# A change to a kernel

A Trainium2 kernel in raw Bass. Each change is traced through the code before it is run; then its result is given, and at the end why.

## The inputs

From the reference program:

~~~python
kernel_name = 'mk_decoder_preln_d1_seqx_r4_10c95d'
~~~

The reference program's inputs, by name, type and shape:

~~~text
x: float32 [16, 128, 512]
ctx_2048: float32 [16, 128, 512]
L0_attn_wq: float32 [2048, 512]
L0_attn_wk: float32 [2048, 512]
L0_attn_wv: float32 [2048, 512]
L0_attn_wo: float32 [512, 2048]
L0_attn_q_norm_w: float32 [128]
L0_attn_k_norm_w: float32 [128]
L0_attn_rope_cos: float32 [512, 64]
L0_attn_rope_sin: float32 [512, 64]
L0_xattn_w: float32 [512]
L0_xattn_u: float32 [512]
L0_ffn_gate_w: float32 [16, 512]
L0_ffn_w1: float32 [16, 704, 512]
L0_ffn_w2: float32 [16, 512, 352]
L0_ffn_shared_w1: float32 [1408, 512]
L0_ffn_shared_w2: float32 [512, 704]
~~~

## The kernel

This version passes the check below. Parts that the changes do not touch are left out, as marked.

~~~python
from contextlib import ExitStack
import concourse.bass as bass
from concourse import mybir
F32 = mybir.dt.float32
F32R = mybir.dt.float32r
I32 = mybir.dt.int32
ACT = mybir.ActivationFunctionType
ALU = mybir.AluOpType
AX = mybir.AxisListType
P = 128
B, T, D = 16, 128, 512
NH, DH = 16, 128
E, TOPK, I = 16, 6, 352
NE = E + 2
KC = D // P
# ... lines 16 to 20 left out
NBLK = (B * T * TOPK + E * (P - 1)) // P
NTAB = NBLK + 1
DW = D + E
# ... lines 24 to 28 left out
NSTEP_B = NG * B
# ... lines 30 to 33 left out
def wait(eng, sem, count):
    if not isinstance(count, int) or count > 0:
        eng.wait_ge(sem, count)
def build(nc, x, ctxT, weights, qw, kw, cos, sin, wkv_w, wkv_u, gateT, out):
    xT_att = nc.dram_tensor("xT_att", (B, P, 2 * D), F32, kind="Internal").ap()
    xT_ffn = nc.dram_tensor("xT_ffn", (B, P, 2 * D), F32, kind="Internal").ap()
    xg = nc.dram_tensor("xg", (NSTEP_B * P, DW), F32, kind="Internal").ap()
    yg = nc.dram_tensor("yg", (NSTEP_B * P, D), F32, kind="Internal").ap()
    with ExitStack() as ctx:
        def sb(name, shape, dt=F32):
            return ctx.enter_context(nc.sbuf_tensor(name, shape, dt))
        def sem(name):
            return ctx.enter_context(nc.semaphore(name))
        xres = sb("xres", [P, B, D])
        w_hl = [sb("w_hi", [P, 2, WCOLS], F32R), sb("w_lo", [P, 2, WCOLS], F32R)]
        raw = sb("raw", [P, 2, PIECE])
        xT = sb("xT", [P, 2, 2, D], F32R)
        ident = sb("ident", [P, P])
        expo = sb("expo", [P, 4])
        st6 = sb("st6", [P, 2, 2, 6])
        mv = sb("mv", [P, 2, 2, 2])
        rstd = sb("rstd", [P, 2, 2])
        nmean = sb("nmean", [P, 2, 2])
        stage = sb("stage", [P, 2, 2, D], F32R)
        hT = sb("hT", [P, 2, IP], F32R)
        ssq = sb("ssq", [P, 4])
        rr = sb("rr", [P, 4])
        rk = sb("rk", [P, 2, HG])
        rden = sb("rden", [P, HG])
        hold = sb("hold", [P, 32])
        kscale = sb("kscale", [P, HG])
        def seg(name):
            return sb(name, [P, KC * 2, T + 1])
        kS, oS, a2, e2, e2v, pS, qS, wrst = (seg(n) for n in ("kS", "oS", "a2", "e2", "e2v", "pS", "qS", "wrst"))
        dE, aA, vS = (sb(n, [P, KC * 2, T]) for n in ("dE", "aA", "vS"))
        wcol = sb("wcol", [P, KC])
        ucol = sb("ucol", [P, KC])
        gate = sb("gate", [P, KC, E])
        gate_hl = sb("gate_hl", [P, 2, KC, E], F32R)
        lg = sb("lg", [P, B, E])
        mx, sm, rsm, cnt = (sb(n, [P, B]) for n in ("mx", "sm", "rsm", "cnt"))
# ... lines 75 to 77 left out
        qkT = sb_early("qkT", [P, 2, 512], F32R)
        vE = sb_early("vE", [P, 2, 2, HG, 130], F32R)
        pT = sb_early("pT", [P, 2, HG, T], F32R)
        oT = sb_early("oT", [P, 2, HG, T], F32R)
        rope = sb_early("rope", [P, NH * DH])
        mask = sb_early("mask", [P, HG, T])
        xn = sb_early("xn", [P, 2, D])
        def flat(t):
            return t[:, :, :].rearrange("p a b -> p (a b)")
        sq, rot = flat(a2)[:, 0:512], flat(e2)[:, 0:512]
        th, ex, on = flat(e2v)[:, 0:256], flat(pS)[:, 0:256], flat(qS)[:, 0:256]
        cos_in, sin_in = flat(kS)[:, 0:NH * DH // 2], flat(oS)[:, 0:NH * DH // 2]
        blank = flat(aA)[:, 2 * D - DW:2 * D]
        qw_in, kw_in = flat(dE)[:, 0:DH], flat(aA)[:, 0:DH]
        bank = [ctx.enter_context(nc.psum_tensor(f"bank{i}", [P, 512], F32)) for i in range(8)]
        piece_in = [sem("piece_in0"), sem("piece_in1")]
# ... lines 94 to 100 stand in the diff
            if not isinstance(count, int):
                sites.append(sem_)
                dve.tensor_copy(hold[:, len(sites):len(sites) + 1], hold[:, 0:1])
        def ln_stats(dve, k, b, slot, used=0):
            for j in range(2):
                dve.bn_stats(st6[:, slot, j, :], xres[:, b + j, :]).then_inc(stats_done, 1)
            for j in range(2):
                wait_apart(dve, stats_done, 2 * k + j + 1)
                dve.bn_aggr(mv[:, slot, j, :], st6[:, slot, j, :]).then_inc(aggr_done, 1)
            dve.wait_ge(aggr_done, 2 * k + 2)
            wait(dve, ln_done, used)
            dve.tensor_scalar(nmean[:, slot, :], mv[:, slot, :, 0], -1.0, None, ALU.mult).then_inc(mean_done, 1)
            dve.tensor_scalar(rstd[:, slot, :], mv[:, slot, :, 1], LN_EPS, None, ALU.add).then_inc(var_done, 1)
        def ln_pool(pool, k, slot):
            pool.wait_ge(var_done, k + 1)
            pool.tensor_tensor(rstd[:, slot, :], rstd[:, slot, :], expo[:, 0:2], ALU.pow).then_inc(rstd_done, 1)
# ... lines 117 to 119 left out
        def ln_norm(act, k, b, slot, to):
            act.wait_ge(nm_done, k + 1)
            for j in range(2):
                act.activation(to[:, j, 0:D], xres[:, b + j, :], ACT.Identity, bias=nmean[:, slot, j:j + 1],
                               scale=rstd[:, slot, j:j + 1]).then_inc(ln_done, 1)
        def transposes(pe, out, src, done):
            for c in range(KC):
                last = pe.transpose(out[:, c * P:(c + 1) * P], src(c), ident[:, :])
            last.then_inc(done, 1)
        def piece_act(act, even, par, gpar, at):
            act.wait_ge(piece_in[par], 8 * even + 16)
            act.activation(w_hl[0][:, gpar, at], raw[:, par, :], ACT.Copy).then_inc(piece_hi, 1)
# ... lines 132 to 139 left out
        ld_x0, ld_x1, ld_x, ld_c, ld_t, consts = sem("ld_x0"), sem("ld_x1"), sem("ld_x"), sem("ld_c"), sem("ld_t"), sem("consts")
        decay, gate_w = sem("decay"), sem("gate_w")
        xT_in = [sem("xT_in0"), sem("xT_in1")]
        trA, hiA, loA, stA, tabs = sem("trA"), sem("hiA"), sem("loA"), sem("stA"), sem("tabs")
# ... lines 144 to 152 left out
        with nc.Block() as block:
            @block.sync
            def _(sp):
                xt = x.rearrange("b t d -> t b d")
                for at, done in ((slice(0, 2), ld_x0), (slice(2, 4), ld_x1), (slice(4, B), ld_x)):
                    sp.dma_start(xres[:, at, :], xt[:, at, :]).then_inc(done, 16)
# ... lines 159 to 162 left out
                for dst, src in ((wcol[:, :], wkv_w), (ucol[:, :], wkv_u), (flat(gate), gateT)):
# ... lines 164 to 185 left out
            def _(act):
                def step(q, par, front, mid):
                    if mid:
                        for j in range(2):
                            act.wait_ge(trA, 2 * q + j + 1)
                            if j == 0 and not (isinstance(q, int) and q < 2):
                                act.wait_ge(stA, 32 * q - 32)
                            act.activation(staging[par][:, j, 0, :], bank[j][:, :], ACT.Copy).then_inc(hiA, 1)
                    if front:
                        ln_norm(act, q + 1, 2 * q + 2, 0, xn)
                    if mid:
                        for i in range(2):
                            piece_act(act, 2 * q, i, 0, bass.ds((2 * q + i) * PIECE, PIECE))
                normed_pairs(act, step)
                act.wait_ge(ld_c, 48)
                act.activation(gate_hl[:, 0, :, :], gate[:, :, :], ACT.Copy).then_inc(gate_w, 1)
            @block.gpsimd
            def _(pool):
                pool.memset(expo[:, :], -0.5).then_inc(consts, 1)
# ... lines 205 to 216 stand in the diff
                    pool.memset(vE[:, par, 0, :, 128:129].bitcast(F32), 1.0).then_inc(consts, 1)
                    pool.memset(vE[:, par, 0, :, 129:130].bitcast(F32), 0.0).then_inc(consts, 1)
                    pool.memset(vE[:, par, 1, :, 128:130].bitcast(F32), 0.0).then_inc(consts, 1)
                def step(q, par, front, mid):
                    if front:
                        ln_pool(pool, q + 1, 0)
                    if mid:
                        for i in range(2):
                            piece_pool(pool, 2 * q + i, i, 0, bass.ds((2 * q + i) * PIECE, PIECE))
# ... lines 226 to 232 stand in the diff
                            dve.wait_ge((ld_x0, ld_x1)[q + 1], 16)
                        else:
                            dve.wait_ge(ld_x, 16)
                        ln_stats(dve, q + 1, 2 * q + 2, 0, used=2 * q + 2)
                    if mid:
                        for j in range(2):
                            dve.wait_ge(hiA, 2 * q + j + 1)
                            dve.tensor_tensor(staging[par][:, j, 1, :], bank[j][:, :],
                                              staging[par][:, j, 0, :].bitcast(F32), ALU.subtract).then_inc(loA, 1)
                normed_pairs(dve, step)
                dve.memset(flat(wrst), 0.0).then_inc(decay, 1)
                dve.wait_ge(decay, 1)
                dve.wait_ge(ld_c, 48)
                for c in range(KC):
                    seg_c = wrst[:, 2 * c:2 * c + 2, :]
                    dve.tensor_scalar(seg_c, seg_c, wcol[:, c:c + 1], None, ALU.add).then_inc(decay, 1)
                dve.wait_ge(decay, 1 + KC)
                dve.memset(wrst[:, :, 0:1], NEG).then_inc(decay, 1)
                dve.wait_ge(gate_w, 1)
                dve.tensor_tensor(gate_hl[:, 1, :, :], gate[:, :, :], gate_hl[:, 0, :, :].bitcast(F32),
# ... lines 253 to 259 stand in the diff
                            pe.wait_ge(ln_done, 2 * q + j + 3)
                            if mid:
                                pe.wait_ge(hiA, 2 * q + j + 1)
                                pe.wait_ge(loA, 2 * q + j + 1)
                            transposes(pe, bank[j], lambda c: xn[:, j, c * P:(c + 1) * P], trA)
                normed_pairs(pe, step)
        (qk_done, s_done, ot_done, v_done, wo_done, pv_done, t_done, sq_done, th_done, ex_done, oT_hi, p_hi,
         v_hi, qkT_hi, k_out, ss_done, oT_lo, p_lo, v_lo, acc_done, rden_done, on_done, qkT_lo,
         mask_done, ms_done, pw_done, rms_done, rot_done) = (sem(n) for n in (
             "qk_done", "s_done", "ot_done", "v_done", "wo_done", "pv_done", "t_done", "sq_done", "th_done",
             "ex_done", "oT_hi", "p_hi", "v_hi", "qkT_hi", "k_out", "ss_done", "oT_lo", "p_lo", "v_lo",
             "acc_done", "rden_done", "on_done", "qkT_lo", "mask_done", "ms_done", "pw_done",
             "rms_done", "rot_done"))
        S_, OT_, V_, Y_, O_, QT_ = bank[2:8]
        v_in = sem("v_in")
        LN_W, LN_LAST = NQ, 2 * NQ - 1
# ... lines 276 to 292 left out
        with nc.Block() as block:
            @block.sync
            def _(sp):
                def step(s, par, b, first, fw, bw, front, mid, back, tail):
# ... lines 297 to 305 left out
                    if isinstance(s, int) and s == 0:
                        sp.wait_ge(blanked, 1)
                    sp.dma_start(xg[bass.ds(s * P, P), :], blank).then_inc(xg_zero, 16)
                    sp.dma_start(yg[bass.ds(s * P, P), :], blank[:, 0:D]).then_inc(xg_zero, 16)
                attention(sp, step)
                sp.wait_ge(xg_zero, 32 * NSTEP_B)
# ... lines 312 to 382 left out
            def _(act):
                def step(s, par, b, first, fw, bw, front, mid, back, tail):
# ... lines 385 to 388 left out
                    if mid:
                        act.wait_ge(t_done, s)
                        act.activation(qkT[:, 0, :], QT_[:, :], ACT.Copy).then_inc(qkT_hi, 1)
                    if front:
                        act.activation(rot[:, 256:512], bank[par][:, 256:512], ACT.Copy).then_inc(k_out, 1)
                        piece_act(act, s + B - par, par, 1 - fw, bass.ds(b * PIECE, PIECE))
                        act.wait_ge(v_done, s + 1)
                        act.activation(vE[:, par, 0, :, 0:DH], heads(V_[:, 0:256]), ACT.Copy).then_inc(v_hi, 1)
                    if back:
                        act.wait_ge(ot_done, s - 1)
                        act.activation(oT[:, 0, :, :], heads(OT_[:, 0:256]), ACT.Copy).then_inc(oT_hi, 1)
                    if mid:
                        act.wait_ge(s_done, s)
                        act.wait_ge(rms_done, s)
                        for h in range(HG):
                            act.activation(th[:, h * T:(h + 1) * T], S_[:, h * T:(h + 1) * T], ACT.Tanh,
                                           scale=rk[:, 1 - par, h:h + 1]).then_inc(th_done, 1)
                        act.wait_ge(th_done, 2 * s)
                        wait(act, p_lo, s - 1)
                        act.activation(ex, th, ACT.Exp, scale=CAP).then_inc(ex_done, 1)
                        act.wait_ge(mask_done, s)
                        act.activation(pT[:, 0, :, :], heads(ex), ACT.Copy).then_inc(p_hi, 1)
                attention(act, step)
            @block.vector
            def _(dve):
                def step(s, par, b, first, fw, bw, front, mid, back, tail):
# ... lines 415 to 424 left out
                    if front:
                        wait(dve, rms_done, s)
                        dve.wait_ge(ss_done, s + 1)
                        dve.tensor_scalar(rr[:, :], ssq[:, :], 1.0 / DH, RMS_EPS, ALU.mult, ALU.add)\
                            .then_inc(ms_done, 1)
                    if tail:
                        dve.wait_ge(wo_done, s - 2)
                        bb = b - 3 if not isinstance(b, int) else (b - 3) % B
                        dve.tensor_tensor(xres[:, bb, :], xres[:, bb, :], Y_[:, :], ALU.add).then_inc(acc_done, 1)
# ... lines 434 to 441 left out
                    if front:
                        dve.wait_ge(pw_done, s + 1)
                        dve.wait_ge(k_out, s + 1)
                        for h in range(HG):
                            at = first * (HG * DH // B) + h * DH
                            dve.scalar_tensor_tensor(out=rot[:, h * DH:(h + 1) * DH],
                                                     in0=bank[par][:, h * DH:(h + 1) * DH], scalar=rr[:, h:h + 1],
                                                     in1=rope[:, bass.ds(at, DH)], op0=ALU.mult,
# ... lines 450 to 466 left out
                dve.tensor_tensor(cos_in, cos_in, sin_in, ALU.add).then_inc(tabs, 1)
# ... lines 468 to 478 left out
            def _(pool):
                def step(s, par, b, first, fw, bw, front, mid, back, tail):
                    if front:
# ... lines 482 to 486 left out
                        piece_pool(pool, s + B, par, 1 - fw, bass.ds(b * PIECE, PIECE))
# ... lines 488 to 490 left out
                attention(pool, step)
                ln_pool(pool, LN_W, 0)
        early.close()
        xnB = sb("xnB", [P, B, DW])
        pr = xnB[:, :, D:DW]
        tg, a1, hid = sb("tg", [P, I])[:, :], sb("a1", [P, I])[:, :], sb("hid", [P, IP])[:, :]
        tri, ones = flat(e2)[:, D:D + P], flat(e2)[:, D + P:D + 2 * P]
        m8 = flat(e2)[:, D + 2 * P:D + 3 * P].rearrange("p (b n) -> p b n", b=B)
        w_col = flat(e2)[0:1, D + 3 * P:D + 3 * P + NTAB].bitcast(I32)
        cc = sb("cc", [P, 2])
        st_need, by_par = sb("st_need", [1, 2, E], I32), sb("by_par", [1, 2, E])
        slot_i = flat(a2)[:, D + P:D + P + TOPK * B].rearrange("p (k b) -> p k b", k=TOPK).bitcast(I32)
        at_i = sb("at_i", [1, NTAB], I32)
        lim_i, lim_f = sb("lim_i", [P, E], I32), sb("lim_f", [P, E])
        sign = sb("sign", [1, E])
# ... lines 506 to 511 stand in the diff
        order, slot, totT, cumT = (quarter(vS, n) for n in range(4))
        runT, pick0 = quarter(dE, 2), quarter(dE, 3)
        pick = [pick0, gt]
        more = rank
        exp_of, par_of, kept = (
            flat(t)[0:1, NTAB * E // 2:NTAB * E // 2 + NTAB] for t in (kS, oS, pS))
        at_f = flat(a2)[0:1, D:D + NTAB]
        (consW, trK, kT_in, o_scan, d2_done, e2a_done, d_done, emin, amin, a2_done, e2_done, aA_done, dE_done,
         e2v_done, ev_done, pscan, qscan, pm_done, qm_done, num_done, den_done, rec_done, y_done, trY,
         res_done, trX, hiW, loW, stW, lg_done, lg_in) = (
             sem(n) for n in (
                 "consW", "trK", "kT_in", "o_scan", "d2_done", "e2a_done", "d_done", "emin", "amin", "a2_done",
                 "e2_done", "aA_done", "dE_done", "e2v_done", "ev_done", "pscan", "qscan", "pm_done",
                 "qm_done", "num_done", "den_done", "rec_done", "y_done", "trY", "res_done", "trX", "hiW",
                 "loW", "stW", "lg_done", "lg_in"))
        fT_in = [sem("fT_in0"), sem("fT_in1")]
        g_done, u_done, ht_done, yF_done, tg_done, a1_done, hid_done, hT_hi, hT_lo, added, stored = (
            sem(n) for n in ("g_done", "u_done", "ht_done", "yF_done", "tg_done", "a1_done", "hid_done", "hT_hi",
# ... lines 530 to 533 left out
        def first(pe, par, fw, half, out, done):
# ... lines 535 to 541 left out
            last.then_inc(done, 1)
# ... lines 543 to 555 left out
        def gate_out(act, src):
            act.activation(tg, src[:, 0:I], ACT.Tanh, scale=0.5).then_inc(tg_done, 1)
        def hidden_hi(act, src):
            act.activation(hT[:, 0, :], src[:, 0:IP], ACT.Copy).then_inc(hT_hi, 1)
        def hidden_lo(dve, src):
            dve.tensor_tensor(hT[:, 1, :], src[:, 0:IP], hT[:, 0, :].bitcast(F32), ALU.subtract).then_inc(hT_lo, 1)
        def gated(dve, src):
            dve.scalar_tensor_tensor(out=a1, in0=tg, scalar=1.0, in1=src[:, 0:I], op0=ALU.add,
# ... lines 564 to 567 left out
        def add_up(dve, tile, src):
            dve.tensor_tensor(xres[:, tile, :], xres[:, tile, :], src[:, :], ALU.add).then_inc(added, 1)
# ... lines 570 to 584 left out
        with nc.Block() as block:
# ... lines 586 to 612 left out
            def _(pe):
                def step(q, front, mid, back, routed, tail, rest):
# ... lines 615 to 618 left out
                    if back:
                        for j in range(2):
                            pe.wait_ge(ln_done, 2 * call_back(q) + j + 1)
                            transposes(pe, bank[4 + j], lambda c: xnB[:, 2 * q - 2 + j, c * P:(c + 1) * P], trX)
                    if front:
                        for j in range(2):
                            pe.wait_ge(ln_done, 2 * call_front(q) + j + 1)
                            transposes(pe, bank[j], lambda c: xnB[:, 2 * q + 2 + j, c * P:(c + 1) * P], trK)
# ... lines 627 to 668 left out
            def _(act):
                def step(q, front, mid, back, routed, tail, rest):
                    if mid:
                        act.wait_ge(d_done, 4 * q + 4)
                        wait(act, pm_done, q)
                        act.activation(aA[:, :, :], dE[:, :, :], ACT.Relu).then_inc(amin, 1)
                        act.wait_ge(amin, q + 1)
                        act.activation(dE[:, :, :], dE[:, :, :], ACT.Relu, scale=-1.0).then_inc(emin, 1)
# ... lines 677 to 681 left out
                    if mid:
# ... lines 683 to 689 left out
                        act.activation(aA[:, :, :], aA[:, :, :], ACT.Exp, scale=-1.0).then_inc(aA_done, 1)
                        act.wait_ge(emin, q + 1)
                        act.activation(dE[:, :, :], dE[:, :, :], ACT.Exp, scale=-1.0).then_inc(dE_done, 1)
# ... lines 693 to 695 left out
                    if routed:
                        act.wait_ge(lg_done, 2 * q - 2)
                        act.activation(lg[:, :, :].rearrange("p b e -> p (b e)")[:, bass.ds((2 * q - 4) * E, 2 * E)],
                                       bank[6][:, 0:2 * E], ACT.Copy).then_inc(lg_in, 1)
                    if back:
                        ln_norm(act, call_back(q), 2 * q - 2, 1, xnB[:, 2 * q - 2:2 * q, :])
                    if front and mid:
                        ln_norm(act, call_front(q), 2 * q + 2, 0, xnB[:, 2 * q + 2:2 * q + 4, :])
                    if back:
                        for j in range(2):
# ... lines 706 to 708 left out
                            act.activation(stage[:, j, 0, :], bank[4 + j][:, :], ACT.Copy).then_inc(hiW, 1)
                    if front:
                        for j in range(2):
                            act.wait_ge(trK, 2 * q + j + 3)
                            act.activation(cj(kS, j)[:, :, 1:T + 1],
                                           bank[j][:, :].rearrange("p (c t) -> p c t", c=KC),
                                           ACT.Copy).then_inc(kT_in, 1)
                    if tail:
                        for i in range(2):
                            piece_act(act, s + PF, i, 1, bass.ds((s + i) * PIECE, PIECE))
# ... lines 719 to 723 left out
                ln_norm(act, LN_W, 0, 0, xnB[:, 0:2, :])
                mixed_pairs(act, step)
            @block.gpsimd
            def _(pool):
                def step(q, front, mid, back, routed, tail, rest):
# ... lines 729 to 738 left out
                    if mid:
# ... lines 740 to 745 left out
                        pool.tensor_tensor(vS[:, :, :], dE[:, :, :], vS[:, :, :], ALU.mult).then_inc(ev_done, 1)
                        pool.wait_ge(pscan, q + 1)
                        pool.tensor_tensor(pS[:, :, 0:T], pS[:, :, 0:T], aA[:, :, :], ALU.mult).then_inc(pm_done, 1)
                        pool.wait_ge(ev_done, q + 1)
                        pool.wait_ge(pm_done, q + 1)
                        pool.tensor_tensor(pS[:, :, 0:T], pS[:, :, 0:T], vS[:, :, :], ALU.add).then_inc(num_done, 1)
                    if tail:
                        for i in range(2):
                            piece_pool(pool, 2 * q - 4 + i + PF, i, 1, bass.ds((2 * q - 4 + i) * PIECE, PIECE))
                mixed_pairs(pool, step)
            @block.vector
            def _(dve):
# ... lines 758 to 762 left out
                def step(q, front, mid, back, routed, tail, rest):
                    if mid:
                        dve.wait_ge(kT_in, 2 * q + 2)
                        dve.tensor_tensor_scan(flat(oS), flat(wrst), flat(kS), NEG, ALU.add, ALU.max)\
                            .then_inc(o_scan, 1)
                        dve.wait_ge(o_scan, q + 1)
                        for c in range(KC):
                            at = slice(2 * c, 2 * c + 2)
                            dve.scalar_tensor_tensor(out=dE[:, at, :], in0=kS[:, at, 1:T + 1],
                                                     scalar=ucol[:, c:c + 1], in1=oS[:, at, 0:T], op0=ALU.add,
# ... lines 773 to 777 left out
                    if back:
                        for j in range(2):
                            dve.wait_ge(trY, 2 * q + j - 1)
                            dve.tensor_tensor(xres[:, 2 * q + j - 2, :], xres[:, 2 * q + j - 2, :],
                                              bank[j][:, :], ALU.add).then_inc(res_done, 1)
# ... lines 783 to 792 left out
                    if mid:
                        dve.wait_ge(a2_done, KC * q + KC)
                        dve.wait_ge(e2_done, q + 1)
                        dve.tensor_tensor_scan(flat(qS), flat(a2), flat(e2), 0.0, ALU.mult, ALU.add)\
# ... lines 797 to 799 left out
                        dve.tensor_tensor(qS[:, :, 0:T], qS[:, :, 0:T], aA[:, :, :], ALU.mult).then_inc(qm_done, 1)
                        dve.wait_ge(dE_done, q + 1)
                        dve.wait_ge(qm_done, q + 1)
                        dve.tensor_tensor(qS[:, :, 0:T], qS[:, :, 0:T], dE[:, :, :], ALU.add).then_inc(den_done, 1)
                        dve.wait_ge(e2v_done, q + 1)
                        dve.tensor_tensor_scan(flat(pS), flat(a2), flat(e2v), 0.0, ALU.mult, ALU.add)\
# ... lines 806 to 809 left out
                    if mid:
                        dve.wait_ge(den_done, q + 1)
                        dve.reciprocal(qS[:, :, 0:T], qS[:, :, 0:T]).then_inc(rec_done, 1)
# ... lines 813 to 823 left out
                        hidden_lo(dve, G0_)
                    if back:
                        for j in range(2):
                            dve.wait_ge(hiW, 2 * q + j - 1)
                            dve.tensor_tensor(stage[:, j, 1, :], bank[4 + j][:, :], stage[:, j, 0, :].bitcast(F32),
                                              ALU.subtract).then_inc(loW, 1)
                    if mid:
                        dve.wait_ge(rec_done, q + 1)
                        dve.wait_ge(num_done, q + 1)
                        dve.tensor_tensor(vS[:, :, :], pS[:, :, 0:T], qS[:, :, 0:T], ALU.mult).then_inc(y_done, 1)
                mixed_pairs(dve, step)
        lgs_done, ex16, routed_op, selg_done = sem("lgs_done"), sem("ex16"), sem("routed_op"), sem("selg_done")
        tables, sums_done, place, pick_done, picked, tab, table_out = (
            sem(n) for n in ("tables", "sums_done", "place", "pick_done", "picked", "tab", "table_out"))
        lo_dve, w_ready, w_hi_pool = sem("lo_dve"), sem("w_ready"), sem("w_hi_pool")
        scattered = [sem(f"scattered{i}") for i in range(4)]
# ... lines 840 to 848 stand in the diff
            over = lambda t: t.unsqueeze(2).to_broadcast([P, B, E])
            dve.memset(flat(run), 1.0).then_inc(routed_op, 1)
            dve.reduce_max(mx[:, :], lg[:, :, :], AX.X).then_inc(routed_op, 1)
            dve.wait_ge(routed_op, 1)
            dve.memset(run[:, :, 0:1], 0.0).then_inc(routed_op, 1)
            dve.wait_ge(routed_op, 2)
            dve.tensor_tensor(lg[:, :, :], lg[:, :, :], over(mx[:, :]), ALU.subtract).then_inc(lgs_done, 1)
            dve.wait_ge(ex16, 1)
            dve.reduce_sum(sm[:, :], pr[:, :, :], AX.X).then_inc(routed_op, 1)
            dve.wait_ge(routed_op, 4)
            dve.reciprocal(rsm[:, :], sm[:, :]).then_inc(routed_op, 1)
            dve.wait_ge(routed_op, 5)
            dve.tensor_tensor(pr[:, :, :], pr[:, :, :], over(rsm[:, :]), ALU.mult).then_inc(routed_op, 1)
            dve.wait_ge(routed_op, 6)
            for b in range(B):
                dve.max(m8[:, b, :], pr[:, b, :]).then_inc(routed_op, 1)
            sixth = m8[:, :, TOPK - 1]
# ... lines 866 to 872 left out
            dve.tensor_tensor_scan(flat(rank), flat(run), flat(eq), 0.0, ALU.mult, ALU.add).then_inc(routed_op, 1)
            dve.wait_ge(routed_op, 26)
            dve.wait_ge(routed_op, 25)
            dve.tensor_tensor(rank[:, :, :], rank[:, :, :], over(cnt[:, :]), ALU.add).then_inc(routed_op, 1)
            dve.wait_ge(routed_op, 27)
            dve.scalar_tensor_tensor(out=eq[:, :, :], in0=rank[:, :, :], scalar=TOPK + 0.5, in1=eq[:, :, :],
                                     op0=ALU.is_lt, op1=ALU.mult).then_inc(routed_op, 1)
            dve.wait_ge(routed_op, 28)
            dve.tensor_tensor(eq[:, :, :], eq[:, :, :], gt[:, :, :], ALU.add).then_inc(selg_done, 1)
        def places(dve):
            dve.wait_ge(selg_done, 1)
            dve.tensor_tensor_scan(flat(order), flat(run), flat(eq), 0.0, ALU.mult, ALU.add).then_inc(place, 1)
# ... lines 885 to 891 left out
            dve.tensor_tensor_scan(flat(cumT), flat(runT), flat(totT), 0.0, ALU.mult, ALU.add).then_inc(place, 1)
# ... lines 893 to 900 left out
            dve.tensor_tensor_scan(cumb[:, :], ones[:, 0:E], nblk[:, :], 0.0, ALU.mult, ALU.add).then_inc(place, 1)
            dve.tensor_tensor(slot[:, :, :], totT[:, :, :].rearrange("p e b -> p b e"),
                              counts[:, 0:B * E].rearrange("p (b e) -> p b e", b=B), ALU.add).then_inc(place, 1)
# ... lines 904 to 906 left out
            dve.tensor_scalar(base[:, :], base[:, :], float(P), None, ALU.mult).then_inc(place, 1)
            dve.wait_ge(place, 11)
            dve.tensor_tensor(slot[:, :, :], slot[:, :, :], base[:, :].unsqueeze(1).to_broadcast([P, B, E]),
                              ALU.add).then_inc(place, 1)
            dve.wait_ge(place, 12)
            for k in range(TOPK):
# ... lines 913 to 920 left out
        def block_table(dve):
            by_e = lambda t: t.unsqueeze(1).to_broadcast([1, NTAB // 2, E])
            by_i = lambda t: t.unsqueeze(2).to_broadcast([1, NTAB // 2, E])
            past, past2 = ([flat(t)[0:1, 0:NTAB // 2 * E].rearrange("p (i e) -> p i e", e=E) for t in pair]
                           for pair in ((kS, oS), (pS, qS)))
            dve.tensor_scalar(freed[:, :], cumb[0:1, :], float(NSH), None, ALU.add).then_inc(table_out, 1)
            dve.wait_ge(tables, 5)
            for h in range(2):
                part = slice(h * (NTAB // 2), (h + 1) * (NTAB // 2))
                dve.tensor_tensor(past[h], by_i(at_f[:, part]), by_e(cumb[0:1, :]), ALU.is_ge).then_inc(tab, 1)
                dve.wait_ge(tab, 4 * h + 1)
                dve.reduce_sum(exp_of[:, part], past[h], AX.X).then_inc(tab, 1)
                dve.tensor_tensor(past2[h], past[h], by_e(sign[:, :]), ALU.mult).then_inc(tab, 1)
                dve.wait_ge(tab, 4 * h + 3)
                dve.reduce_sum(par_of[:, part], past2[h], AX.X).then_inc(tab, 1)
            dve.wait_ge(tab, 8)
            dve.tensor_scalar(w_at, par_of, float(WCOLS), None, ALU.mult).then_inc(table_out, 1)
            dve.tensor_scalar(kept, exp_of, E - 1.0, None, ALU.min).then_inc(tab, 1)
# ... lines 939 to 944 stand in the diff
                dve.tensor_tensor(past2[h].rearrange("p i e -> p (i e)").rearrange("p (e v) -> p e v", e=E),
                                  cumb[0:1, :].unsqueeze(2).to_broadcast([1, E, NTAB // 2]),
                                  halves[:, :, 1 - h].unsqueeze(1).to_broadcast([1, E, NTAB // 2]),
                                  ALU.is_ge).then_inc(stored_by, 1)
                dve.wait_ge(stored_by, 3 * h + 1)
                dve.reduce_sum(by_par[:, h, :], past2[h].rearrange("p i e -> p (i e)")
                               .rearrange("p (e v) -> p e v", e=E), AX.X).then_inc(stored_by, 1)
                dve.wait_ge(stored_by, 3 * h + 2)
                dve.tensor_scalar(st_need[:, h, :], by_par[:, h, :], 16.0, -16.0 * h, ALU.mult, ALU.add)\
                    .then_inc(stored_by, 1)
        GATE, UP, HT_, YF, TX_ = bank[0:2], bank[2:4], bank[4], bank[5:7], bank[7]
        PIECES = B
        CHUNKS = PIECES // 2
        ring = [flat(t)[:, 0:2 * PIECE] for t in (kS, oS, e2v, wrst)]
        ring_in = [sem(f"ring_in{i}") for i in range(len(ring))]
# ... lines 960 to 971 left out
        with nc.Block() as block:
            @block.sync
            def _(sp):
# ... lines 975 to 993 left out
                def chunk(n, slot):
                    src = weights[bass.ds(2 * n + (PF + B + PIECES), 2)].rearrange("n p c -> p n c")
# ... lines 996 to 1003 left out
                for b in range(B):
                    sp.wait_ge(g_in[b], 16 * TOPK)
# ... lines 1006 to 1010 left out
            def _(pe):
                def step(s, par, b, fw, bw, front, back):
# ... lines 1013 to 1017 left out
                        pe.wait_ge(fT_in[par], 8 * (s - par) + 16)
                        first(pe, par, fw, 0, GATE[par], g_done)
                    if back:
                        pe.wait_ge(hid_done, s)
                        hidden_transposes(pe, HT_)
                    if s == EARLY + 2:
                        pe.wait_ge(selg_done, 1)
                        pe.wait_ge(tables, 3)
                        pe.matmul(counts[:, 0:B * E], tri, flat(eq), start=True, stop=True)
                        pe.matmul(counts[:, B * E:2 * B * E], ones, flat(eq), start=True, stop=True)\
                            .then_inc(sums_done, 1)
                    if front:
                        first(pe, par, fw, 1, UP[par], u_done)
                    if back:
                        pe.wait_ge(hT_hi, s)
                        pe.wait_ge(hT_lo, s)
                        second(pe, bw, YF[1 - par])
                shared(pe, step)
                def transposed(par, done):
                    transposes(pe, TX_, lambda c: xin[:, par, c * P:(c + 1) * P], done)
                def first_at(par, at, half_, out_, done):
                    n = 0
                    for c in range(KC):
                        for a, w in TERMS:
                            last = pe.matmul(out_[:, 0:I], xT[:, par, a, c * P:(c + 1) * P],
                                             flat(w_hl[w])[:, bass.ds(at + (c * 2 * I + half_ * I), I)],
                                             start=n == 0, stop=n == 11)
                            n += 1
                    last.then_inc(done, 1)
                def second_at(at, out_):
                    n = 0
                    for c in range(IC):
                        for a, w in TERMS:
                            last = pe.matmul(out_[:, :], hT[:, a, c * P:(c + 1) * P],
                                             flat(w_hl[w])[:, bass.ds(at + (W2_AT + c * D), D)],
                                             start=n == 0, stop=n == 3 * IC - 1)
                            n += 1
                    last.then_inc(yF_done, 1)
                def block_step(i, par, front, nxt, load, back):
                    if front:
                        at = pe.value_load(w_at[0:1, bass.ds(i, 1)], min_val=0, max_val=WCOLS)
                        need = pe.value_load(w_need[0:1, bass.ds(i, 1)], min_val=PIECES, max_val=PIECES + (E - 1) * CHUNKS)
                        pe.wait_ge(w_ready, need)
# ... lines 1061 to 1066 left out
                    if nxt:
                        pe.wait_ge(x_in[1 - par], 8 * (i + 1 - (1 - par)) + 16)
# ... lines 1069 to 1071 left out
                    if back:
                        last_at = pe.value_load(w_at[0:1, bass.ds(i - 1, 1)], min_val=0, max_val=WCOLS)
# ... lines 1074 to 1076 left out
                pe.wait_ge(table_out, 3)
                pe.wait_ge(x_in[0], 16)
                transposed(0, trS)
                sparse(pe, block_step)
            @block.scalar
            def _(act):
                def step(s, par, b, fw, bw, front, back):
                    if back:
                        act.wait_ge(ht_done, s)
                        hidden_hi(act, HT_)
                    if front:
                        act.wait_ge(g_done, s + 1)
                        wait(act, a1_done, s)
                        gate_out(act, GATE[par])
                        act.wait_ge(u_done, s + 1)
                        piece_act(act, s + PF - par, par, 1 - fw, bass.ds(b * PIECE, PIECE))
                act.wait_ge(lgs_done, 1)
# ... lines 1094 to 1099 stand in the diff
                    col = act.value_load(w_col[0:1, bass.ds(i, 1)], min_val=D, max_val=DW - 1)
                    act.activation(cc[:, par:par + 1], xin[:, par, bass.ds(col, 1)], ACT.Copy, scale=0.5)\
                        .then_inc(cc_done, 1)
                def block_step(i, par, front, nxt, load_, back):
                    if back:
                        act.wait_ge(ht_done, NSH + i)
                        hidden_hi(act, HT_)
                    if front:
                        act.wait_ge(g_done, NSH + i + 1)
                        act.wait_ge(a1_done, NSH + i)
                        gate_out(act, GATE[par])
                    if load_:
                        act.wait_ge(trS, i + 1)
                        act.wait_ge(cc_done, i + 1)
                        load(i + 2, par)
                    if nxt:
                        act.wait_ge(trS, i + 2)
                        split_hi(i + 1, 1 - par)
                    if back:
                        act.wait_ge(yF_done, NSH + i)
                        if not (isinstance(i, int) and i < 3):
                            act.wait_ge(y_st[1 - par], 8 * (i - 1 - (1 - par)))
# ... lines 1122 to 1134 stand in the diff
            def _(pool):
                pool.memset(flat(runT), 1.0).then_inc(zeroed, 1)
                pool.memset(ones, 1.0).then_inc(zeroed, 1)
                pool.iota(lim_i[:, :], [[P, E]], base=0, channel_multiplier=0).then_inc(zeroed, 1)
                pool.iota(at_i[:, :], [[1, NTAB]], base=0, channel_multiplier=0).then_inc(zeroed, 1)
                pool.memset(sign[:, :], 1.0).then_inc(zeroed, 1)
                pool.wait_ge(zeroed, 5)
                pool.memset(runT[:, :, 0:1], 0.0).then_inc(tables, 1)
                pool.tensor_copy(lim_f[:, :], lim_i[:, :]).then_inc(tables, 1)
                pool.affine_select(out=tri, in_=ones, compare_op=ALU.is_ge, fill=0.0, base=-1,
                                   pattern=[[1, P]], channel_multiplier=-1).then_inc(tables, 1)
# ... lines 1146 to 1152 stand in the diff
                        wait(pool, scattered[n % 4], 16 * (n // 4))
# ... lines 1154 to 1159 stand in the diff
                pool.wait_ge(zeroed, 6)
                pool.wait_ge(added, NSH)
                pool.wait_ge(stored_by, 6)
                def gather_add(k):
                    e = min(E - TOPK + k, E - 1)
                    for h in range(2):
                        pool.wait_ge(y_st[h], pool.value_load(st_need[0:1, h, e:e + 1], min_val=16,
                                                              max_val=16 * ((NBLK + 1) // 2)))
                        pool.tensor_tensor(held[:, 2 + 2 * k + h:3 + 2 * k + h], held[:, 0:1], held[:, 0:1], ALU.mult)\
                            .then_inc(hold_done, 1)
                    pool.wait_ge(hold_done, 2 * k + 2)
                    for b in range(B):
                        wait(pool, g_in[b], 16 * k)
                        pool.indirect_dma_start(out=xres[:, b, :], out_offset=None, in_=yg[:, :],
                                                in_offset=bass.IndirectOffsetOnAxis(ap=slot_i[:, k, b:b + 1], axis=0),
                                                compute_op=ALU.add).then_inc(g_in[b], 16)
                for e in range(1, E):
                    if e == 1:
                        pool.wait_ge(yF_done, NSH)
                    else:
                        pool.wait_ge(yF_done, pool.value_load(freed[0:1, e - 2:e - 1], min_val=NSH, max_val=NSH + NBLK))
                    pool.tensor_tensor(held[:, 14:15], held[:, 0:1], held[:, 1:2], ALU.mult).then_inc(zeroed, 1)
                    for c in range(CHUNKS):
                        n = (e - 1) * CHUNKS + c
                        at = slice(2 * c * PIECE, 2 * (c + 1) * PIECE)
                        pool.wait_ge(ring_in[n % 4], 16 * (n // 4) + 16)
                        pool.tensor_copy(w_hl[0][:, e % 2, at], ring[n % 4]).then_inc(w_hi_pool, 1)
# ... lines 1187 to 1192 stand in the diff
                gather_add(5)
            @block.vector
            def _(dve):
                def piece_dve(s, par, gpar, b):
                    dve.wait_ge(piece_hi, PF + s + 1)
                    dve.tensor_tensor(w_hl[1][:, gpar, b * PIECE:(b + 1) * PIECE], raw[:, par, :],
                                      w_hl[0][:, gpar, b * PIECE:(b + 1) * PIECE].bitcast(F32),
                                      ALU.subtract).then_inc(lo_dve if s < B else w_ready, 1)
                def step(s, par, b, fw, bw, front, back):
                    if back:
                        dve.wait_ge(hT_hi, s)
                        hidden_lo(dve, HT_)
                    if front:
                        dve.wait_ge(tg_done, s + 1)
                        gated(dve, GATE[par])
# ... lines 1208 to 1222 left out
                def split_lo(par):
                    dve.tensor_tensor(xT[:, par, 1, :], TX_[:, :], xT[:, par, 0, :].bitcast(F32),
                                      ALU.subtract).then_inc(xs_lo, 1)
                def block_step(i, par, front, nxt, load_, back):
# ... lines 1227 to 1232 left out
                    if front:
# ... lines 1234 to 1239 left out
                        hidden(dve, i, UP[par], cc[:, par:par + 1])
# ... lines 1241 to 1290 left out
~~~

## The check

Each version is built for the chip and then run in the instruction-level simulator with its race detector on. The run must end, and the outputs must be finite and agree with the reference within bounds. A version can fail by a data race, a semaphore race, a deadlock, NaN or inf, wrong values, a read of memory that it has not written, or a refusal by the build. The simulator fills memory that was never written with NaN and refuses most reads of bytes that still belong to an earlier tile.

## Change 1, to the kernel above

~~~diff
--- before.py
+++ after.py
@@ -94,7 +94,7 @@
         piece_hi, piece_lo = sem("piece_hi"), sem("piece_lo")
         stats_done, aggr_done, rstd_done, ln_done = sem("stats_done"), sem("aggr_done"), sem("rstd_done"), sem("ln_done")
         var_done, mean_done, nm_done = sem("var_done"), sem("mean_done"), sem("nm_done")
-        ident_done, blanked, xg_zero = sem("ident_done"), sem("blanked"), sem("xg_zero")
+        blanked, xg_zero = sem("blanked"), sem("xg_zero")
         sites = []
         def wait_apart(dve, sem_, count):
             wait(dve, sem_, count)
@@ -205,12 +205,12 @@
                 pool.memset(ident[:, :], 0.0).then_inc(consts, 1)
                 pool.wait_ge(consts, 2)
                 pool.affine_select(out=ident[:, :], in_=ident[:, :], compare_op=ALU.not_equal, fill=1.0, base=0,
-                                   pattern=[[-1, P]], channel_multiplier=1).then_inc(ident_done, 1)
+                                   pattern=[[-1, P]], channel_multiplier=1).then_inc(consts, 1)
                 pool.memset(mask[:, :, :], 1.0).then_inc(consts, 1)
                 pool.memset(kscale[:, :], SCALE / CAP).then_inc(consts, 1)
                 pool.memset(hold[:, :], 0.0).then_inc(consts, 1)
                 pool.memset(blank, 0.0).then_inc(blanked, 1)
-                pool.wait_ge(consts, 5)
+                pool.wait_ge(consts, 6)
                 pool.affine_select(out=mask[:, :, :], in_=mask[:, :, :], compare_op=ALU.is_ge, fill=0.0, base=0,
                                    pattern=[[0, HG], [1, T]], channel_multiplier=-1).then_inc(consts, 1)
                 for par in range(2):
@@ -226,7 +226,7 @@
                 normed_pairs(pool, step)
             @block.vector
             def _(dve):
-                dve.wait_ge(consts, 5)
+                dve.wait_ge(consts, 6)
                 def step(q, par, front, mid):
                     if front:
                         if isinstance(q, int):
@@ -253,7 +253,7 @@
                                   ALU.subtract).then_inc(gate_w, 1)
             @block.tensor
             def _(pe):
-                pe.wait_ge(ident_done, 1)
+                pe.wait_ge(consts, 3)
                 def step(q, par, front, mid):
                     if front:
                         for j in range(2):
@@ -506,6 +506,7 @@
         nblk, cumb, base = sb("nblk", [P, E]), sb("cumb", [P, E]), sb("base", [P, E])
         w_at, w_need = (flat(a2)[0:1, D + 224 + h * NTAB:D + 224 + (h + 1) * NTAB].bitcast(I32) for h in range(2))
         freed = sb("freed", [1, E], I32)
+        r_need = flat(dE)[0:1, 0:NTAB].bitcast(I32)
         def quarter(t, n):
             return flat(t)[:, n * B * E:(n + 1) * B * E].rearrange("p (x y) -> p x y", y=E)
         gt, eq, rank, run = (quarter(aA, n) for n in range(4))
@@ -840,9 +841,11 @@
         x_in, y_st = [sem("x_in0"), sem("x_in1")], [sem("y_st0"), sem("y_st1")]
         trS, xs_hi, xs_lo, y_out = sem("trS"), sem("xs_hi"), sem("xs_lo"), sem("y_out")
         g_in = [sem(f"g_in{b}") for b in range(B)]
+        rounds = sem("rounds")
         cc_done, zeroed, hold_done, stored_by = sem("cc_done"), sem("zeroed"), sem("hold_done"), sem("stored_by")
         counts = bank[7]
         held = sb("held", [P, 16])
+        landed = sb("landed", [P, TOPK])
         xin = xnB
         ysb = [flat(a2)[:, 0:D], flat(e2)[:, 0:D]]
         def routing(dve):
@@ -939,6 +942,7 @@
             dve.wait_ge(tab, 9)
             dve.tensor_scalar(w_need, kept, float(CHUNKS), float(PIECES), ALU.mult, ALU.add).then_inc(table_out, 1)
             dve.tensor_scalar(w_col, kept, float(D), None, ALU.add).then_inc(table_out, 1)
+            dve.tensor_scalar(r_need, kept, 1.0, float(TOPK), ALU.add, ALU.min).then_inc(table_out, 1)
             halves = at_f.rearrange("p (v two) -> p v two", two=2)
             for h in range(2):
                 dve.wait_ge(tab, 8 + h)
@@ -1094,6 +1098,8 @@
                 act.activation(pr[:, :, :], lg[:, :, :], ACT.Exp).then_inc(ex16, 1)
                 shared(act, step)
                 def load(i, par):
+                    need = act.value_load(r_need[0:1, bass.ds(i, 1)], min_val=1, max_val=TOPK)
+                    act.wait_ge(rounds, need)
                     act.dma_start(xin[:, par, :], xg[bass.ds(i * P, P), :]).then_inc(x_in[par], 16)
                 def split_hi(i, par):
                     act.activation(xT[:, par, 0, :], TX_[:, :], ACT.Copy).then_inc(xs_hi, 1)
@@ -1122,13 +1128,11 @@
                         act.activation(ysb[1 - par], YF[1 - par][:, :], ACT.Copy).then_inc(y_out, 1)
                         act.wait_ge(y_out, i)
                         act.dma_start(yg[bass.ds((i - 1) * P, P), :], ysb[1 - par]).then_inc(y_st[1 - par], 16)
-                for i in range(4):
-                    act.wait_ge(scattered[i], 16 * TOPK * B // 4)
+                act.wait_ge(table_out, 5)
                 act.wait_ge(u_done, NSH)
                 for par in range(2):
                     load(par, par)
                 act.wait_ge(trS, 1)
-                act.wait_ge(table_out, 4)
                 split_hi(0, 0)
                 sparse(act, block_step)
             @block.gpsimd
@@ -1146,7 +1150,7 @@
                 pool.memset(sign[:, :].rearrange("p (e two) -> p e two", two=2)[:, :, 1], -1.0).then_inc(tables, 1)
                 pool.tensor_copy(at_f, at_i[:, :]).then_inc(tables, 1)
                 pool.wait_ge(xg_zero, 32 * NSTEP_B)
-                for k in range(TOPK):
+                def scatter(k):
                     pool.wait_ge(picked, k + 1)
                     for b in range(B):
                         n = k * B + b
@@ -1154,6 +1158,11 @@
                         pool.indirect_dma_start(out=xg[:, :], out_offset=bass.IndirectOffsetOnAxis(
                             ap=slot_i[:, k, b:b + 1], axis=0), in_=xnB[:, b, :], in_offset=None)\
                             .then_inc(scattered[n % 4], 16)
+                    for i in range(4):
+                        pool.wait_ge(scattered[i], 4 * B * (k + 1))
+                    pool.memset(landed[:, k:k + 1], 0.0).then_inc(rounds, 1)
+                for k in range(3):
+                    scatter(k)
                 pool.wait_ge(w_ready, PIECES)
                 pool.wait_ge(table_out, 1)
                 pool.memset(held[:, :], 0.0).then_inc(zeroed, 1)
@@ -1187,6 +1196,8 @@
                         pool.wait_ge(w_hi_pool, n + 1)
                         pool.tensor_tensor(w_hl[1][:, e % 2, at], ring[n % 4],
                                            w_hl[0][:, e % 2, at].bitcast(F32), ALU.subtract).then_inc(w_ready, 1)
+                    if 3 <= e + 2 < TOPK:
+                        scatter(e + 2)
                     if e >= E - 4:
                         gather_add(e - (E - 4))
                 gather_add(4)
~~~

### Trace

**Step 1. Hunks in order.**
- Semaphore list: `ident_done` goes. The `ident` `affine_select` now increments `consts`.
- Pool and Vector waits on `consts` go from 5 to 6. TensorE waits `consts` 3 in place of `ident_done` 1.
- `r_need` is a new int32 view of `flat(dE)[0:1, 0:NTAB]`.
- New semaphore `rounds` and new SBUF tensor `landed` [P, 6].
- `block_table` gains one write, `r_need`, with a fifth `table_out` increment.
- ACT `load` gains a `value_load` of `r_need` and a wait on `rounds`. It writes `xin[:, par, :]` from `xg`.
- ACT prologue: the four full `scattered` waits go, and `table_out` 5 is awaited before the loads.
- Pool: the scatter loop becomes `scatter(k)`. Rounds 0 to 2 stay in front; rounds 3 to 5 move to the end of trips e = 1, 2, 3.

**Step 2. Does `consts` count right?** Increments in Pool order: expo 1, ident memset 2, ident select 3, mask 4, kscale 5, hold 6. `blank` increments `blanked`. So `wait_ge(consts, 6)` covers exactly the six. Could TensorE's `consts` 3 be met by the mask memset instead of the select? All six come from one Pool queue, and the Trainium skill gives GpSimdE as a strict FIFO queue. The kernel also uses the same form on the same engine: `pe.wait_ge(tables, 3)`, where a fourth and a fifth `tables` increment follow on Pool. The third completion is the select, so `ident` is whole before the first transpose. Later waits on `consts` in left-out lines cannot be seen; a larger total can only meet them, not starve them.

**Step 3. Are the bytes of `r_need` free and written?** NBLK = (12288 + 2032) // 128 = 111, so NTAB = 112. `r_need` takes elements 0 to 111 of `dE`. `quarter(dE, 2)` begins at 512 and `quarter(dE, 3)` at 768, so neither `runT` nor `pick0` is touched. The write follows `dve.wait_ge(tab, 9)`, and the ninth `tab` increment is the one on `kept`. ACT reads after `act.wait_ge(table_out, 5)`, whose five increments are freed, w_at, w_need, w_col, r_need. Values are min(e + 1, 6), within the declared 1 to 6. `landed` adds 24 bytes a partition; the total cannot be formed from the printed lines.

**Step 4. Do the round counts agree?** In a round, 16 scatters go to four semaphores, four each, so each gains 4 × 16 = 64. `4 * B * (k + 1)` is 64, 128, ..., 384, and the old full value 16·6·16/4 is 384 too. The `landed` memset stands behind all four waits on its queue, so `rounds` k + 1 means that round k has landed.

**Step 5. Is min(e + 1, 6) enough for the destination rows of `xg`?** If pick k is the k-th smallest expert of a token, its expert is at least k, so expert e receives nothing after round e. The picking lines are left out, but `e = min(E - TOPK + k, E - 1)` in `gather_add` bounds pick k by that ascending order. The table gives each block one expert, so later scatters write other blocks' rows. On the destination side the relaxation is sound.

**Step 6. Can ACT and Pool wait on each other?** ACT blocks in `load(i + 2)`. Rounds 0 to 2 precede the trips. At e = 2 Pool waits for expert 0's blocks (`freed[0]`), with 4 rounds done, enough for blocks of experts 0 to 3. At e = 3 it waits for expert 1 with 5 rounds, enough through expert 4. From e = 4 on, all 6 are in. A two-block lookahead would have to reach expert 4 while expert 0 finishes, which needs nearly empty experts; the average is 768 tokens, 6 blocks. No hang with ordinary inputs.

**Step 7. What do the moved scatters read?** `in_=xnB[:, b, :]` for b = 0 to 15: the normed rows with their router weights. What does `load` write? `act.dma_start(xin[:, par, :], ...)`, and the unchanged line is `xin = xnB`. So `load(0, 0)` overwrites `xnB[:, 0, :]` and `load(1, 1)` overwrites `xnB[:, 1, :]`, all DW columns. These are the sources of the b = 0 and b = 1 scatters of every round.

In the earlier version the four waits `act.wait_ge(scattered[i], 16 * TOPK * B // 4)` held the first load until all six rounds had read and landed. Those waits were also the guard over this write-after-read, and they are removed.

**Step 8. Does anything new order them?** ACT's first load waits for `table_out` 5, `u_done` NSH and `rounds` at least need. For block 0 of expert 0 need is 1, so only round 0 is behind it. For `scatter(1)` and `scatter(2)`, b = 0, no printed wait ties them to the load: `table_out` and `u_done` come from Vector and TensorE and say nothing of the scatters.

Now `scatter(3)` at e = 1. Pool has waited `yF_done` NSH, `added` NSH, `stored_by` 6, ring chunks and `picked` 4. None is an increment that follows ACT's `load(0, 0)`; that load signals only `x_in[0]`, which TensorE awaits. In the other direction the load would need `rounds` 4, and block 0 asks 1. So the read of `xnB[:, 0, :]` and the DMA write of it have no order either way. The engines are independent processors, and the Trainium skill, on DMA, says that only a completion semaphore orders two DMAs. This is an unordered pair in SBUF.

**Step 9. What about the later rounds?** `scatter(4)` follows `yF_done` at `freed[0]`, so where expert 0 has a block, block 0 has been loaded and used. Its b = 0 source is then certainly a gathered block, not tile 0 of the tokens. So wrong rows would go into `xg` for rounds 4 and 5: finite, but a wrong result. The loads into slots 0 and 1 also go on while those scatters read.

**Step 10. Forecast.** The `consts` merge, the table, the counts and the destination rows close. The alias `xin = xnB` does not: rounds 1 to 5 still read slots 0 and 1 while loads write them. The unordered pair is met in the run before any output is compared, so a data race is expected first, with wrong values behind it.

Verdict before the run: it fails with a data race (chance of passing: 3 in 100).

### Result

The version failed with a data race.

~~~text
RaceCondition: Single-core race (core 0)
WRITE(xnB) without proper synchronization with prior op READ(xnB) that updates scattered0 to 144, but this WRITE only waited on scattered0 >= 64. Both are SDMA packets (numbered per (queue, engine) ring, over the whole run, in the order their producers registered them): prior is packets on SWDGE queue 0 (qPoolDynamic) engines 0,1,2,3,4,5,6,7,8,9,10,11,12,13,14,15 (#32 on engine 0); current is packets on HWDGE queue of Activation (qActDynamicHW) engines 0,1,2,3,4,5,6,7,8,9,10,11,12,13,14,15 (#0 on engine 0): different DMA queues, and nothing but a waited semaphore orders packets across queues.  [cut]
Prior Instruction I-9459 :  PL DMACopy out=[dt.float32@xg_set:[[528, 16384], [1, 528]]] in=[dt.float32@xnB_set:[[8448, 128], [1, 528]], dt.int32@a2_set+672:[[1032, 128], [1, 1]], R[Pool_last_index_9457]] queue=qPoolDynamic mode=Copy oob_is_err=True cce_op=AluOpType.bypass single_packet=False ant_dge_precooked=False  update:S[scattered0]+=16
Current Instruction I-9053 : ACT DMACopy wait:S[rounds]>=R[Activation_tmp_load_dE_9043] out=[dt.float32@xnB_set:[[8448, 128], [1, 528]]] in=[dt.float32@xg_set:[[528, 128], [1, 528]]] queue=qActDynamicHW mode=Copy oob_is_err=True cce_op=AluOpType.bypass single_packet=False ant_dge_precooked=True  update:S[x_in0]+=16
  F
~~~

## Trying a fix

Step 8 found this. The prior READ raises `scattered0` to 144, so it is round 2's b = 0 scatter; the WRITE, `load`'s first DMA, counted only 64, one round. Early loads need a buffer other than `xnB`; `stage` has no printed use in the last block.

~~~diff
--- before.py
+++ after.py
@@ -847,5 +847,6 @@
         held = sb("held", [P, 16])
         landed = sb("landed", [P, TOPK])
-        xin = xnB
+        xin = stage[:, :, :, :].rearrange("p a b c -> p (a b c)")[:, 0:2 * DW]\
+            .rearrange("p (a c) -> p a c", a=2).bitcast(F32)
         ysb = [flat(a2)[:, 0:D], flat(e2)[:, 0:D]]
         def routing(dve):
~~~

Loads now write 1056 of the 2048 elements that `stage` holds per partition, so every scatter keeps its rows in `xnB`, and no space is added. Earlier users of `stage` should be ordered before the loads through the last shared tile and `u_done` at `NSH`; that rests on left-out store waits. Left-out lines of the last block that use `stage`, or `dE` under `r_need`, are the remaining risk. Rows of `xg` written by later rounds belong to other blocks. Chance of passing: 83 in 100.

The patched version passed the check.

The patched version passed, and the patch cures the fault: loads no longer write the rows that later scatters read, and the early loads stay. It was not run on a chip. Nothing printed is given up. The patch leaves the limit of step 6 in place: where experts 1 to 3, or 2 to 4, are nearly all empty, Pool and Activation can still wait on each other without end. That `stage` is idle in the last block, with its earlier users ordered before the loads, rested on left-out lines; the run found no conflict there but does not print those waits.

## Why change 1 failed

The deciding rule comes from the message and from the Trainium skill on DMA: with no drain or barrier between them, only a waited completion semaphore orders DMAs on different queues. Before the change, the four waits `act.wait_ge(scattered[i], 16 * TOPK * B // 4)` protected the alias `xin = xnB`.

A chip is exposed too (not run): in the failing version `scatter(4)` follows expert 0's blocks, so where that expert has one it reads overwritten rows.

The trace in hindsight. The forecast was right. Step 7 decided it, by finding the alias and the removed guard; step 8 showed that `rounds` 1 leaves later scatters unordered and already included `scatter(2)`, the scatter in the message. Step 5 rested on left-out picking lines and step 6 on average expert loads; step 3 saw only quarters 2 and 3 of `dE`. Step 2 asked only whether left-out waits on `consts` could starve, while the added increment could also let an unchanged wait through one increment early. The failing run stops too early to settle these, but the patched version keeps those edits and passed, which supports them for the test's inputs. Step 9's wrong rows have the same cause; the patched version lacks them, since its loads no longer write `xnB`.

To carry over. When a full-completion wait is replaced by a partial one, list every buffer the old wait protected, sources as well as destinations, and resolve aliases such as `xin = xnB` before accepting the smaller count.
